# Selector table expanded on chip from a compact input, with the host-side array preparation folded into the entry function

A Trainium2 kernel in raw Bass, reviewed for correctness before it was run.

## The reference

~~~python
import numpy as np
import jax
import jax.numpy as jnp
def _softmax(x, axis=-1):
    return jax.nn.softmax(x, axis=axis)
def _gelu(x):
    return jax.nn.gelu(x, approximate=True)
def _silu(x):
    return jax.nn.silu(x)
def _sigmoid(x):
    return jax.nn.sigmoid(x)
def _layernorm(x, axis=-1, eps=1e-05):
    m = jnp.mean(x, axis=axis, keepdims=True)
    v = jnp.var(x, axis=axis, keepdims=True)
    return (x - m) / jnp.sqrt(v + eps)
def _scatter_add(tgt, idx, src, axis=0):
    return tgt.at[idx].add(src)
def _segment_sum(src, seg, n):
    return jax.ops.segment_sum(src, seg, n)
kernel_name = 'mk_vit_tower_postln_d1_tok_img768_r4_ef3a3f'
def setup_inputs(seed: int=0):
    np.random.seed(seed)
    _w = jnp.asarray
    def _rec_inputs():
        import jax
        import jax.numpy as jnp
        _rk = jax.random.key(seed)
        x = -0.000356955 + 1 * jax.random.normal(jax.random.fold_in(_rk, 1), (32, 3, 64, 64), jnp.float32)
        return x
    x = _rec_inputs()
    def _L0_tok_setup():
        import jax, jax.numpy as jnp
        import numpy as np
        PATCH = 16
        EMBED = 192
        IN_DIM = PATCH * PATCH * 3
        def extract_patches(x, p):
            B, C, H, Wd = x.shape
            h, w = (H // p, Wd // p)
            xr = x.reshape(B, C, h, p, w, p)
            xr = xr.transpose(0, 2, 4, 3, 5, 1)
            return xr.reshape(B, h * w, p * p * C)
        key = jax.random.key(seed)
        kx, kw, kb = jax.random.split(key, 3)
        x = jax.random.normal(kx, (128, 3, 224, 224), dtype=jnp.float32)
        bound = 1.0 / np.sqrt(IN_DIM)
        W = jax.random.uniform(kw, (EMBED, IN_DIM), jnp.float32, -bound, bound)
        b = jax.random.uniform(kb, (EMBED,), jnp.float32, -bound, bound)
        return {'x': x, 'W': W, 'b': b}
    _L0_tok_all = _L0_tok_setup()
    _L0_tok_in = {k: v for k, v in _L0_tok_all.items() if k in ('W', 'b')}
    del _L0_tok_all
    def _L0_attn_setup():
        import jax, jax.numpy as jnp
        import numpy as np
        L = 4
        D_MODEL = 192
        D_STATE = 16
        D_CONV = 4
        EXPAND = 2
        D_INNER = EXPAND * D_MODEL
        DT_RANK = (D_MODEL + 15) // 16
        B = 2
        T = 512
        LN_EPS = 1e-05
        def _layernorm(x, g, b):
            mu = jnp.mean(x, axis=-1, keepdims=True)
            var = jnp.mean(jnp.square(x - mu), axis=-1, keepdims=True)
            return (x - mu) * jax.lax.rsqrt(var + LN_EPS) * g + b
        def _mamba_layer(x, inw, convw, convb, xpw, dtw, dtb, A_log, Dp, outw):
            Tn = x.shape[1]
            xz = jnp.einsum('btd,ed->bte', x, inw)
            xin, z = jnp.split(xz, 2, axis=-1)
            xp = jnp.pad(xin, ((0, 0), (D_CONV - 1, 0), (0, 0)))
            xc = convb
            for k in range(D_CONV):
                xc = xc + xp[:, k:k + Tn, :] * convw[:, k]
            xc = jax.nn.silu(xc)
            dbl = jnp.einsum('bti,ei->bte', xc, xpw)
            dt, Bs, Cs = jnp.split(dbl, [DT_RANK, DT_RANK + D_STATE], axis=-1)
            dt = jax.nn.softplus(jnp.einsum('btr,dr->btd', dt, dtw) + dtb)
            A = -jnp.exp(A_log)
            dA = jnp.exp(jnp.einsum('btd,dn->btdn', dt, A))
            dBu = (dt * xc)[..., None] * Bs[:, :, None, :]
            def step(h, inp):
                dA_t, dBu_t, C_t = inp
                h = dA_t * h + dBu_t
                y = jnp.einsum('bdn,bn->bd', h, C_t)
                return (h, y)
            h0 = jnp.zeros((x.shape[0], D_INNER, D_STATE), x.dtype)
            _, ys = jax.lax.scan(step, h0, (jnp.swapaxes(dA, 0, 1), jnp.swapaxes(dBu, 0, 1), jnp.swapaxes(Cs, 0, 1)))
            y = jnp.swapaxes(ys, 0, 1) + xc * Dp
            y = y * jax.nn.silu(z)
            return jnp.einsum('bti,ei->bte', y, outw)
        key = jax.random.key(seed)
        ks = jax.random.split(key, 12)
        s = 0.02
        x = jax.random.normal(ks[0], (B, T, D_MODEL), dtype=jnp.float32)
        in_proj_w = jax.random.normal(ks[1], (L, 2 * D_INNER, D_MODEL), dtype=jnp.float32) * s
        conv_w = jax.random.normal(ks[2], (L, D_INNER, D_CONV), dtype=jnp.float32) * s
        conv_b = jnp.zeros((L, D_INNER), dtype=jnp.float32)
        x_proj_w = jax.random.normal(ks[3], (L, DT_RANK + 2 * D_STATE, D_INNER), dtype=jnp.float32) * s
        dt_proj_w = jax.random.normal(ks[4], (L, D_INNER, DT_RANK), dtype=jnp.float32) * s
        dt_proj_b = jax.random.normal(ks[5], (L, D_INNER), dtype=jnp.float32) * 0.1
        A_log = jnp.log(jnp.broadcast_to(jnp.arange(1, D_STATE + 1, dtype=jnp.float32), (L, D_INNER, D_STATE)))
        D_param = jnp.ones((L, D_INNER), dtype=jnp.float32)
        out_proj_w = jax.random.normal(ks[6], (L, D_MODEL, D_INNER), dtype=jnp.float32) * s
        ln_g = jnp.ones((L, D_MODEL), dtype=jnp.float32)
        ln_b = jnp.zeros((L, D_MODEL), dtype=jnp.float32)
        return {'x': x, 'in_proj_w': in_proj_w, 'conv_w': conv_w, 'conv_b': conv_b, 'x_proj_w': x_proj_w, 'dt_proj_w': dt_proj_w, 'dt_proj_b': dt_proj_b, 'A_log': A_log, 'D_param': D_param, 'out_proj_w': out_proj_w, 'ln_g': ln_g, 'ln_b': ln_b}
    _L0_attn_all = _L0_attn_setup()
    _L0_attn_in = {k: v for k, v in _L0_attn_all.items() if k in ('in_proj_w', 'conv_w', 'conv_b', 'x_proj_w', 'dt_proj_w', 'dt_proj_b', 'A_log', 'D_param', 'out_proj_w', 'ln_g', 'ln_b')}
    del _L0_attn_all
    def _L0_ffn_setup():
        import jax, jax.numpy as jnp
        import numpy as np
        B, S, H, F, E, TOP_K = (4, 512, 192, 768, 8, 2)
        key = jax.random.key(seed)
        ks = jax.random.split(key, 6)
        x = jax.random.normal(ks[0], (B, S, H), dtype=jnp.float32)
        Wr = jax.random.normal(ks[1], (E, H), dtype=jnp.float32) * 0.02
        Wi = jax.random.normal(ks[2], (E, F, H), dtype=jnp.float32) * 0.02
        bi = jnp.zeros((E, F), dtype=jnp.float32)
        Wo = jax.random.normal(ks[3], (E, H, F), dtype=jnp.float32) * 0.02
        bo = jnp.zeros((E, H), dtype=jnp.float32)
        return {'x': x, 'Wr': Wr, 'Wi': Wi, 'bi': bi, 'Wo': Wo, 'bo': bo}
    _L0_ffn_all = _L0_ffn_setup()
    _L0_ffn_in = {k: v for k, v in _L0_ffn_all.items() if k in ('Wr', 'Wi', 'bi', 'Wo', 'bo')}
    del _L0_ffn_all
    return {'x': x, 'L0_tok_W': _L0_tok_in['W'], 'L0_tok_b': _L0_tok_in['b'], 'L0_attn_in_proj_w': _L0_attn_in['in_proj_w'], 'L0_attn_conv_w': _L0_attn_in['conv_w'], 'L0_attn_conv_b': _L0_attn_in['conv_b'], 'L0_attn_x_proj_w': _L0_attn_in['x_proj_w'], 'L0_attn_dt_proj_w': _L0_attn_in['dt_proj_w'], 'L0_attn_dt_proj_b': _L0_attn_in['dt_proj_b'], 'L0_attn_A_log': _L0_attn_in['A_log'], 'L0_attn_D_param': _L0_attn_in['D_param'], 'L0_attn_out_proj_w': _L0_attn_in['out_proj_w'], 'L0_attn_ln_g': _L0_attn_in['ln_g'], 'L0_attn_ln_b': _L0_attn_in['ln_b'], 'L0_ffn_Wr': _L0_ffn_in['Wr'], 'L0_ffn_Wi': _L0_ffn_in['Wi'], 'L0_ffn_bi': _L0_ffn_in['bi'], 'L0_ffn_Wo': _L0_ffn_in['Wo'], 'L0_ffn_bo': _L0_ffn_in['bo']}
def reference(x, L0_tok_W, L0_tok_b, L0_attn_in_proj_w, L0_attn_conv_w, L0_attn_conv_b, L0_attn_x_proj_w, L0_attn_dt_proj_w, L0_attn_dt_proj_b, L0_attn_A_log, L0_attn_D_param, L0_attn_out_proj_w, L0_attn_ln_g, L0_attn_ln_b, L0_ffn_Wr, L0_ffn_Wi, L0_ffn_bi, L0_ffn_Wo, L0_ffn_bo):
    import jax
    import jax.numpy as jnp
    def _L0_tok_ref(x, W, b):
        import jax, jax.numpy as jnp
        import numpy as np
        PATCH = 16
        EMBED = 192
        IN_DIM = PATCH * PATCH * 3
        def extract_patches(x, p):
            B, C, H, Wd = x.shape
            h, w = (H // p, Wd // p)
            xr = x.reshape(B, C, h, p, w, p)
            xr = xr.transpose(0, 2, 4, 3, 5, 1)
            return xr.reshape(B, h * w, p * p * C)
        patches = extract_patches(x, PATCH)
        return jnp.einsum('bnd,ed->bne', patches, W) + b
    def _L0_attn_ref(x, in_proj_w, conv_w, conv_b, x_proj_w, dt_proj_w, dt_proj_b, A_log, D_param, out_proj_w, ln_g, ln_b):
        import jax, jax.numpy as jnp
        import numpy as np
        L = 4
        D_MODEL = 192
        D_STATE = 16
        D_CONV = 4
        EXPAND = 2
        D_INNER = EXPAND * D_MODEL
        DT_RANK = (D_MODEL + 15) // 16
        B = 2
        T = 512
        LN_EPS = 1e-05
        def _layernorm(x, g, b):
            mu = jnp.mean(x, axis=-1, keepdims=True)
            var = jnp.mean(jnp.square(x - mu), axis=-1, keepdims=True)
            return (x - mu) * jax.lax.rsqrt(var + LN_EPS) * g + b
        def _mamba_layer(x, inw, convw, convb, xpw, dtw, dtb, A_log, Dp, outw):
            Tn = x.shape[1]
            xz = jnp.einsum('btd,ed->bte', x, inw)
            xin, z = jnp.split(xz, 2, axis=-1)
            xp = jnp.pad(xin, ((0, 0), (D_CONV - 1, 0), (0, 0)))
            xc = convb
            for k in range(D_CONV):
                xc = xc + xp[:, k:k + Tn, :] * convw[:, k]
            xc = jax.nn.silu(xc)
            dbl = jnp.einsum('bti,ei->bte', xc, xpw)
            dt, Bs, Cs = jnp.split(dbl, [DT_RANK, DT_RANK + D_STATE], axis=-1)
            dt = jax.nn.softplus(jnp.einsum('btr,dr->btd', dt, dtw) + dtb)
            A = -jnp.exp(A_log)
            dA = jnp.exp(jnp.einsum('btd,dn->btdn', dt, A))
            dBu = (dt * xc)[..., None] * Bs[:, :, None, :]
            def step(h, inp):
                dA_t, dBu_t, C_t = inp
                h = dA_t * h + dBu_t
                y = jnp.einsum('bdn,bn->bd', h, C_t)
                return (h, y)
            h0 = jnp.zeros((x.shape[0], D_INNER, D_STATE), x.dtype)
            _, ys = jax.lax.scan(step, h0, (jnp.swapaxes(dA, 0, 1), jnp.swapaxes(dBu, 0, 1), jnp.swapaxes(Cs, 0, 1)))
            y = jnp.swapaxes(ys, 0, 1) + xc * Dp
            y = y * jax.nn.silu(z)
            return jnp.einsum('bti,ei->bte', y, outw)
        for l in range(L):
            residual = x
            h = _mamba_layer(x, in_proj_w[l], conv_w[l], conv_b[l], x_proj_w[l], dt_proj_w[l], dt_proj_b[l], A_log[l], D_param[l], out_proj_w[l])
            h = _layernorm(h, ln_g[l], ln_b[l])
            x = h + residual
        return x
    def _L0_ffn_ref(x, Wr, Wi, bi, Wo, bo):
        import jax, jax.numpy as jnp
        import numpy as np
        B, S, H, F, E, TOP_K = (4, 512, 192, 768, 8, 2)
        xf = x.reshape(-1, x.shape[-1])
        router_logits = jnp.einsum('th,eh->te', xf, Wr)
        topk_vals, topk_idx = jax.lax.top_k(router_logits, TOP_K)
        routing_weights = jax.nn.softmax(topk_vals, axis=-1)
        h = jnp.einsum('th,efh->etf', xf, Wi) + bi[:, None, :]
        h = jax.nn.gelu(h, approximate=False)
        expert_out = jnp.einsum('etf,ehf->eth', h, Wo) + bo[:, None, :]
        expert_out = jnp.transpose(expert_out, (1, 0, 2))
        gathered = jnp.take_along_axis(expert_out, topk_idx[:, :, None], axis=1)
        out = jnp.einsum('tk,tkh->th', routing_weights, gathered)
        return out.reshape(x.shape)
    h = _L0_tok_ref(x, L0_tok_W, L0_tok_b)
    h = _layernorm(h + _L0_attn_ref(h, L0_attn_in_proj_w, L0_attn_conv_w, L0_attn_conv_b, L0_attn_x_proj_w, L0_attn_dt_proj_w, L0_attn_dt_proj_b, L0_attn_A_log, L0_attn_D_param, L0_attn_out_proj_w, L0_attn_ln_g, L0_attn_ln_b), axis=-1)
    h = _layernorm(h + _L0_ffn_ref(h, L0_ffn_Wr, L0_ffn_Wi, L0_ffn_bi, L0_ffn_Wo, L0_ffn_bo), axis=-1)
    return h
_drawn_inputs = setup_inputs
def setup_inputs(seed=0):
    import zlib
    import numpy as np
    out = dict(_drawn_inputs(seed))
    spreads = {'L0_attn_conv_b': (0.0, 0.1),
     'L0_attn_D_param': (1.0, 0.2),
     'L0_attn_ln_g': (1.0, 0.2),
     'L0_attn_ln_b': (0.0, 0.1),
     'L0_ffn_bi': (0.0, 0.393),
     'L0_ffn_bo': (0.0, 0.1)}
    factors = {'L0_attn_x_proj_w': 8.0,
     'L0_attn_dt_proj_w': 64.0,
     'L0_attn_dt_proj_b': 8.0,
     'L0_attn_A_log': 56.334}
    for name, (base, spread) in spreads.items():
        noise = np.random.default_rng([zlib.crc32(name.encode()), seed]).standard_normal(out[name].shape)
        drawn = base * np.exp(spread * noise) if base else spread * noise
        out[name] = jnp.asarray(drawn.astype(out[name].dtype))
    for name, factor in factors.items():
        out[name] = (out[name] * factor).astype(out[name].dtype)
    return out
~~~

## The kernel before

This version passed the check below.

Parts that the change does not touch are left out, as marked.

~~~python
import concourse.bass as bass
from concourse import mybir
from contextlib import ExitStack
import numpy as np
LAYERS = 4
D = 192
DI = 384
NST = 16
RANK = 12
KCONV = 4
T = 16
B = 32
G = 2
GB = B // G
GT = GB * T
NTOK = B * T
C = DI // 128
DK = D // 2
PATCH = 768
PC = PATCH // 128
EPS = 1e-5
A_LOG_MAX = 80.0
PAIRS = NST // 2
UNITS = PAIRS * C
RUNS = LAYERS * G
E = 8
F = 768
FC = F // 128
TC = NTOK // 128
SM_CONVW, SM_CONVB, SM_DTB, SM_DP = 0, 4, 5, 6
SM = 7
def tower_program(nc, patches, tok_w, tok_b, in_w, xp_w, dt_w, out_w, lngb, smalls, a_log,
                  wr, wi, bi, wo, bo, eye, sel, iota8, out):
    fp32 = mybir.dt.float32
    bf16 = mybir.dt.bfloat16
    u32 = mybir.dt.uint32
    ALU = mybir.AluOpType
    ACT = mybir.ActivationFunctionType
    RA, RH, RC, RCB = 6, 4, 4, 3
    ctx = ExitStack()
    with ctx:
        def sb(name, shape, dt=fp32):
            return ctx.enter_context(nc.sbuf_tensor(name, shape, dt))
        def pb(name, shape, dt=fp32):
            return ctx.enter_context(nc.psum_tensor(name, shape, dt))
        def sem(name):
            return ctx.enter_context(nc.semaphore(name))
        ident = sb("ident", [128, 128])
        sel_sb = sb("sel_sb", [128, 2 * NST, 128], bf16)
        hg = sb("hg", [128, 2, FC, NTOK])
        pat_sb = hg[:, 0, :, :]
        dA = hg[:, 1, 0:RA, :]
        tokw_sb = sb("tokw_sb", [128, PC, D])
        tokb_sb = sb("tokb_sb", [128, D])
        sm_sb = sb("sm_sb", [128, LAYERS, C, SM])
        alog_sb = sb("alog_sb", [128, LAYERS, C, NST])
        acap_sb = sb("acap_sb", [128, LAYERS, C, NST])
        ea_sb = sb("ea_sb", [128, LAYERS, C, NST])
        na_sb = sb("na_sb", [128, LAYERS, C, NST])
        lngb_sb = sb("lngb_sb", [128, LAYERS, 2, D])
        inw_sb = sb("inw_sb", [DK, 2, 2 * DI])
        xpw_sb = sb("xpw_sb", [128, C, 128])
        dtw_sb = sb("dtw_sb", [RANK, DI])
        outw_sb = sb("outw_sb", [128, C, D])
        zeros = sb("zeros", [128, 512], bf16)
        h0 = sb("h0", [128, G, 2, D])
        xres = sb("xres", [128, G, 2, D])
        resb = sb("resb", [128, G, 2, D])
        xT = sb("xT", [DK, G, 2, GT])
        acc = sb("acc", [128, C, GT])
        xc = sb("xc", [128, G, C, GT])
        sz = sb("sz", [128, G, C, GT])
        dtlow = sb("dtlow", [RANK, GT])
        BC = sb("BC", [128, G, GT], bf16)
        rem = sb("rem", [128, GT])
        rem2 = sb("rem2", [128, GT])
        absx = sb("absx", [128, C, GT])
        xdt = sb("xdt", [128, C, GT])
        raw = sb("raw", [128, C + 1, GT])
        zexp = sb("zexp", [128, C, GT])
        lnw = sb("lnw", [128, C, GT])
        wm1 = sb("wm1", [128, C, GT])
        lp = sb("lp", [128, C, GT])
        dt = sb("dt", [128, G, C, GT])
        u = sb("u", [128, G, C, GT])
        hs = sb("hs", [128, RH, 2 * GT])
        hC = sb("hC", [128, RC, 2 * GT])
        Cb = sb("Cb", [128, RCB, 2 * GT])
        ys = sb("ys", [128, C, GT])
        yg = sb("yg", [128, C, GT])
# ... lines 91 to 96 left out
        nrmg = sb("nrmg", [128, 2, D])
        iota_sb = sb("iota_sb", [128, E])
        wr_sb = sb("wr_sb", [DK, 2, E])
        bo_sb = sb("bo_sb", [E, D])
        bi_sb = sb("bi_sb", [128, E, FC])
        wi_sb = sb("wi_sb", [DK, 2, 2, F])
        wo_sb = sb("wo_sb", [128, 2, FC, D])
        hsum = sb("hsum", [128, TC, D])
        fst = sb("fst", [128, TC, 6])
        fmv = sb("fmv", [128, TC, 2])
        fvpe = sb("fvpe", [128, TC])
        frstd = sb("frstd", [128, TC])
        hh = sb("hh", [128, TC, D])
        hT = sb("hT", [DK, 2, NTOK])
        top = sb("top", [128, TC, 8])
        topi = sb("topi", [128, TC, 8], u32)
        topf = sb("topf", [128, TC, 8])
        gap = sb("gap", [128, TC])
        egap = sb("egap", [128, TC])
        den = sb("den", [128, TC])
        wtop = sb("wtop", [128, 2, TC])
        gw = sb("gw", [128, TC, E])
        gw2 = sb("gw2", [128, TC, E])
        gate = sb("gate", [128, TC, E])
        gateT = sb("gateT", [E, NTOK])
        facc = sb("facc", [128, TC, D])
        fout = sb("fout", [128, TC, D])
        psY = pb("psY", [128, 2, 512])
        psB = pb("psB", [128, 2, 512])
        psD = pb("psD", [128, 2, 512])
        psC = pb("psC", [128, 512])
        psS = pb("psS", [128, 512])
        def Y(c):
            return psY[:, c // 2, (c % 2) * GT:(c % 2 + 1) * GT]
        def half(i):
            return psS[:, i * GT:(i + 1) * GT]
        def bt(ap):
            return ap.rearrange("p (b t) -> p b t", t=T)
        ld_const, ld_tok, ld_sm = sem("ld_const"), sem("ld_tok"), sem("ld_sm")
        ld_pre, ld_post = sem("ld_pre"), sem("ld_post")
        zeros_set, dA_zero, mhalf_set, acap_done = sem("zeros_set"), sem("dA_zero"), sem("mhalf_set"), sem("acap_done")
        ea_done, na_done = sem("ea_done"), sem("na_done")
        tok_mm, tok_done, h0_done = sem("tok_mm"), sem("tok_done"), sem("h0_done")
        xT_mm, xT_done = sem("xT_mm"), sem("xT_done")
        in_mm = sem("in_mm")
        conv0, conv1, conv2, conv3 = sem("conv0"), sem("conv1"), sem("conv2"), sem("conv3")
        z_done, xc_done = sem("z_done"), sem("xc_done")
        xp_mm, dtlow_done, bch = sem("xp_mm"), sem("dtlow_done"), sem("bch")
        rem_done, bcm, rem2_done, bcl = sem("rem_done"), sem("bcm"), sem("rem2_done"), sem("bcl")
        dt_mm, abs_done, xdt_done, raw_done = sem("dt_mm"), sem("abs_done"), sem("xdt_done"), sem("raw_done")
        zexp_done, lnw_done, wm1_done = sem("zexp_done"), sem("lnw_done"), sem("wm1_done")
        lpa, lpb, lpc = sem("lpa"), sem("lpb"), sem("lpc")
        dt_done, u_done = sem("dt_done"), sem("u_done")
        B_mm, C_mm, Cb_done = sem("B_mm"), sem("C_mm"), sem("Cb_done")
        dA_done, mul_done, scan_done, hC_done, y_mm = (sem("dA_done"), sem("mul_done"), sem("scan_done"),
                                                       sem("hC_done"), sem("y_mm"))
        y_zero = sem("y_zero")
        ys_done, yg_done, out_mm, bst_done, mv_done = (sem("ys_done"), sem("yg_done"), sem("out_mm"),
                                                       sem("bst_done"), sem("mv_done"))
        vpe_done, rstd_done, resb_done, nrm_done, nrmg_done, x_done = (
            sem("vpe_done"), sem("rstd_done"), sem("resb_done"), sem("nrm_done"), sem("nrmg_done"), sem("x_done"))
        out_done = sem("out_done")
        ld_ffn, ld_wi, ld_wo = sem("ld_ffn"), [sem("ld_wi0"), sem("ld_wi1")], [sem("ld_wo0"), sem("ld_wo1")]
        hsum_done, fst_done, fmv_done = sem("hsum_done"), sem("fst_done"), sem("fmv_done")
        fvpe_done, frstd_done, hh_done = sem("fvpe_done"), sem("frstd_done"), sem("hh_done")
        hT_mm, hT_done, logit_mm = sem("hT_mm"), sem("hT_done"), sem("logit_mm")
        top_done, topi_done, gap_done, egap_done = (sem("top_done"), sem("topi_done"), sem("gap_done"),
                                                    sem("egap_done"))
        topf_done, den_done, w1_done, w2_done = sem("topf_done"), sem("den_done"), sem("w1_done"), sem("w2_done")
        gw_done, gate_done, gateT_mm, gateT_done = (sem("gw_done"), sem("gate_done"), sem("gateT_mm"),
                                                    sem("gateT_done"))
        bo_mm, facc_done = sem("bo_mm"), sem("facc_done")
        up_mm, gelu_done, down_mm = sem("up_mm"), sem("gelu_done"), sem("down_mm")
        fin_done = sem("fin_done")
        LDPRE, LDPOST = 3 * 16, 1 * 16
        with nc.Block() as block:
            @block.sync
            def _(sp):
                sp.dma_start(tokw_sb[:, :, :], tok_w).then_inc(ld_tok, 16)
                for j in range(PC):
                    sp.dma_start(pat_sb[:, j, :], patches[:, j, :]).then_inc(ld_tok, 16)
                sp.dma_start(tokb_sb[:, :], tok_b).then_inc(ld_const, 16)
                sp.dma_start(ident[:, :], eye).then_inc(ld_const, 16)
                sp.dma_start(sel_sb[:, :, :], sel).then_inc(ld_const, 16)
                sp.dma_start(sm_sb[:, :, :, :], smalls).then_inc(ld_sm, 16)
                sp.dma_start(alog_sb[:, :, :, :], a_log).then_inc(ld_sm, 16)
                sp.dma_start(lngb_sb[:, :, :, :], lngb).then_inc(ld_sm, 16)
                def load_pre(l):
                    if l:
                        sp.wait_ge(dt_mm, 2 * 2 * l)
                    sp.dma_start(inw_sb[:, :, :], in_w[l]).then_inc(ld_pre, 16)
                    sp.dma_start(xpw_sb[:, :, :], xp_w[l]).then_inc(ld_pre, 16)
                    sp.dma_start(dtw_sb[:, :], dt_w[l]).then_inc(ld_pre, 16)
                def load_post(l):
                    if l:
                        sp.wait_ge(out_mm, 2 * l)
                    sp.dma_start(outw_sb[:, :, :], out_w[l]).then_inc(ld_post, 16)
                load_pre(0)
                load_post(0)
                sp.dma_start(iota_sb[:, :], iota8).then_inc(ld_ffn, 16)
                sp.dma_start(wr_sb[:, :, :], wr).then_inc(ld_ffn, 16)
                sp.dma_start(bo_sb[:, :], bo).then_inc(ld_ffn, 16)
                sp.dma_start(bi_sb[:, :, :], bi).then_inc(ld_ffn, 16)
                for e in range(2):
                    sp.dma_start(wi_sb[:, e, :, :], wi[e]).then_inc(ld_wi[e], 16)
                    sp.dma_start(wo_sb[:, e, :, :], wo[e]).then_inc(ld_wo[e], 16)
                for l in range(1, LAYERS):
                    load_pre(l)
                    load_post(l)
            @block.tensor
            def _(pe):
                def tok(g):
                    if g:
                        pe.wait_ge(xT_done, g)
                    pe.wait_ge(ld_tok, 16 * (1 + PC))
                    for j in range(2):
                        lo = g * GT + j * 128
                        for k in range(PC):
                            mm = pe.matmul(psS[:, j * D:(j + 1) * D], pat_sb[:, k, lo:lo + 128], tokw_sb[:, k, :],
                                           start=(k == 0), stop=(k == PC - 1))
                    mm.then_inc(tok_mm, 1)
                def transposes(q, g):
                    pe.wait_ge(x_done, q + 1)
                    if q < 2:
                        pe.wait_ge(h0_done, q + 1)
# ... lines 222 to 227 left out
                    for h in range(2):
                        for k in range(2):
                            mm = pe.matmul(half(h), inw_sb[:, k, (e + h) * 128:(e + h + 1) * 128], xT[:, g, k, :],
                                           start=(k == 0), stop=(k == 1))
                    mm.then_inc(in_mm, 1)
                def pre_a(s, g, l):
                    pe.wait_ge(ld_pre, LDPRE * (l + 1))
                    pe.wait_ge(xT_done, s + 1)
                    in_proj(g, 0)
                def pre_b(s, g):
                    pe.wait_ge(raw_done, 2 * s + 1)
                    in_proj(g, 2)
                def pre_c(s, g):
                    pe.wait_ge(raw_done, 2 * s + 2)
                    in_proj(g, 4)
                def x_proj(s, g):
                    pe.wait_ge(xc_done, s + 1)
                    pe.wait_ge(z_done, s + 1)
                    for c in range(C):
                        mm = pe.matmul(half(0), xpw_sb[:, c, :], xc[:, g, c, :], start=(c == 0), stop=(c == C - 1))
                    mm.then_inc(xp_mm, 1)
                def dt_proj_a(s):
                    pe.wait_ge(dtlow_done, s + 1)
                    pe.wait_ge(rem_done, s + 1)
                    for c in range(2):
                        mm = pe.matmul(half(c), dtw_sb[:, c * 128:(c + 1) * 128], dtlow[:, :], start=True, stop=True)
                    mm.then_inc(dt_mm, 1)
                def dt_proj_b(s):
                    pe.wait_ge(xdt_done, C * s + 2)
                    pe.matmul(half(0), dtw_sb[:, 256:384], dtlow[:, :], start=True, stop=True).then_inc(dt_mm, 1)
                def out_proj(s, l):
                    pe.wait_ge(yg_done, s + 1)
                    pe.wait_ge(ld_post, LDPOST * (l + 1))
                    pe.wait_ge(xdt_done, C * min(s + 2, RUNS))
                    for j in range(2):
                        for c in range(C):
                            mm = pe.matmul(psS[:, j * D:(j + 1) * D], yg[:, c, j * 128:(j + 1) * 128], outw_sb[:, c, :],
                                           start=(c == 0), stop=(c == C - 1))
                    mm.then_inc(out_mm, 1)
                def broadcast(s, g, p):
                    n = PAIRS * s + p
                    if p == 0:
                        pe.wait_ge(bcl, s + 1)
                    if n >= 2:
                        pe.wait_ge(mul_done, C * (n - 1))
                    for i in range(2):
                        mm = pe.matmul(psB[:, n % 2, i * GT:(i + 1) * GT], sel_sb[:, 2 * p + i, :], BC[:, g, :],
                                       start=True, stop=True)
                    mm.then_inc(B_mm, 1)
                    if n >= 1:
                        pe.wait_ge(Cb_done, n)
                    for i in range(2):
                        mm = pe.matmul(psC[:, i * GT:(i + 1) * GT], sel_sb[:, NST + 2 * p + i, :], BC[:, g, :],
                                       start=True, stop=True)
                    mm.then_inc(C_mm, 1)
                def y_clear(s):
                    if s:
                        pe.wait_ge(ys_done, C * s)
                    for i in range(2):
                        pe.matmul(psY[:, i, :], zeros[:, 0:128], zeros[:, :], start=True, stop=False,
                                  skip_group_check=True)
                def y_sum(s, k):
                    n = UNITS * s + k
                    pe.wait_ge(hC_done, n + 1)
                    for i in range(2):
                        mm = pe.matmul(Y(k % C), ident[:, :], hC[:, n % RC, i * GT:(i + 1) * GT],
                                       start=False, stop=(k >= UNITS - C and i == 1), skip_group_check=True)
                    mm.then_inc(y_mm, 1)
                pe.wait_ge(ld_const, 48)
                pe.wait_ge(zeros_set, 1)
                tok(0)
                transposes(0, 0)
                tok(1)
                transposes(1, 1)
                pe.wait_ge(xT_done, 2)
                pre_a(0, 0, 0)
                pre_b(0, 0)
                pre_c(0, 0)
                x_proj(0, 0)
                dt_proj_a(0)
                dt_proj_b(0)
                LAG = 3
                for s in range(RUNS):
                    l, g = s // 2, s % 2
                    for k in range(UNITS + LAG):
# ... lines 313 to 326 left out
                        if s + 1 < RUNS:
# ... lines 328 to 338 left out
                            if k == 19:
                                dt_proj_b(q)
                out_proj(RUNS - 1, LAYERS - 1)
            @block.scalar
            def _(act):
                def xT_copy(q, g):
                    act.wait_ge(xT_mm, q + 1)
                    act.activation(xT[:, g, :, :], psS[0:DK, :].rearrange("p (k n) -> p k n", k=2),
                                   ACT.Copy).then_inc(xT_done, 1)
                def raw_copy(s, i):
                    act.wait_ge(in_mm, 3 * s + i + 1)
# ... lines 350 to 352 left out
                    act.activation(raw[:, 2 * i:2 * i + 2, :], psS[:, :].rearrange("p (i n) -> p i n", i=2),
                                   ACT.Copy).then_inc(raw_done, 1)
                def conv_last_tap(s, l, c):
                    act.wait_ge(raw_done, 2 * s + c // 2 + 1)
# ... lines 357 to 366 left out
                    act.activation(sz[:, g, 1:3, :], psS[:, :].rearrange("p (i n) -> p i n", i=2),
                                   ACT.Silu).then_inc(z_done, 1)
                def x_proj_out(s, g):
                    act.wait_ge(xp_mm, s + 1)
                    act.activation(dtlow[:, :], psS[0:RANK, 0:GT], ACT.Copy).then_inc(dtlow_done, 1)
                    act.activation(BC[:, g, :], half(0), ACT.Copy).then_inc(bch, 1)
                def dt_bias(s, l, c):
                    act.wait_ge(dt_mm, 2 * s + c // 2 + 1)
                    if c == 0 and s > 0:
                        act.wait_ge(dt_done, s)
                    act.activation(xdt[:, c, :], half(c % 2), ACT.Identity,
                                   bias=sm_sb[:, l, c, SM_DTB:SM_DTB + 1]).then_inc(xdt_done, 1)
                def softplus_exp(s):
                    act.wait_ge(xdt_done, C * (s + 1))
                    if s:
                        act.wait_ge(lpc, s)
                    act.activation(absx[:, :, :], xdt[:, :, :], ACT.Abs).then_inc(abs_done, 1)
                    act.wait_ge(abs_done, s + 1)
                    act.activation(zexp[:, :, :], absx[:, :, :], ACT.Exp, scale=-1.0).then_inc(zexp_done, 1)
                def softplus_ln(s):
                    act.wait_ge(zexp_done, s + 1)
                    act.activation(lnw[:, :, :], zexp[:, :, :], ACT.Ln, bias=1.0).then_inc(lnw_done, 1)
                def decay(s, l, g, k):
                    p, c = k // C, k % C
                    n = UNITS * s + k
                    if k == 0:
                        act.wait_ge(dt_done, s + 1)
                    if n >= RA:
                        act.wait_ge(scan_done, n - RA + 1)
                    for i in range(2):
                        st = 2 * p + i
                        a = act.activation(bt(dA[:, n % RA, i * GT:(i + 1) * GT])[:, :, 1:T],
                                           bt(dt[:, g, c, :])[:, :, 1:T], ACT.Exp,
                                           scale=na_sb[:, l, c, st:st + 1])
                    a.then_inc(dA_done, 1)
                def C_copy(s, p):
                    n = PAIRS * s + p
                    act.wait_ge(C_mm, n + 1)
                    if n >= RCB:
                        act.wait_ge(hC_done, C * (n - RCB + 1))
                    act.activation(Cb[:, n % RCB, :], psC[:, :], ACT.Copy).then_inc(Cb_done, 1)
                act.wait_ge(ld_sm, 48)
                act.wait_ge(acap_done, 1)
                act.activation(ea_sb[:, :, :, :], acap_sb[:, :, :, :], ACT.Exp).then_inc(ea_done, 1)
                act.wait_ge(ea_done, 1)
                act.activation(na_sb[:, :, :, :], ea_sb[:, :, :, :], ACT.Copy, scale=-1.0).then_inc(na_done, 1)
                xT_copy(0, 0)
                xT_copy(1, 1)
                raw_copy(0, 0)
                raw_copy(0, 1)
                for c in range(C):
                    conv_last_tap(0, 0, c)
                silus(0, 0)
                x_proj_out(0, 0)
                for c in range(C):
                    dt_bias(0, 0, c)
                softplus_exp(0)
                softplus_ln(0)
                act.wait_ge(na_done, 1)
                act.wait_ge(dA_zero, 1)
                for s in range(RUNS):
                    l, g = s // 2, s % 2
                    q = s + 1
                    for k in range(UNITS):
                        if k == 0:
                            C_copy(s, 0)
                        decay(s, l, g, k)
                        if k % C == 1 and k // C + 1 < PAIRS:
                            C_copy(s, k // C + 1)
                        if q < RUNS:
                            ql, qg = q // 2, q % 2
                            if s > 0 and k == 8:
                                xT_copy(q, qg)
                            if k == 10:
                                raw_copy(q, 0)
                                conv_last_tap(q, ql, 0)
                                conv_last_tap(q, ql, 1)
                            if k == 12:
                                raw_copy(q, 1)
                                conv_last_tap(q, ql, 2)
                            if k == 14:
                                silus(q, qg)
                            if k == 16:
# ... lines 450 to 460 left out
            def _(dve):
# ... lines 462 to 489 left out
                def softplus_end(s, g):
# ... lines 491 to 493 left out
                    dve.wait_ge(lpc, s + 1)
                    dve.scalar_tensor_tensor(dt[:, g, :, :], xdt[:, :, :], 0.0, lnw[:, :, :], ALU.max,
                                             ALU.add).then_inc(dt_done, 1)
                    dve.wait_ge(dt_done, s + 1)
                    dve.tensor_tensor(u[:, g, :, :], dt[:, g, :, :], xc[:, g, :, :], ALU.mult).then_inc(u_done, 1)
                def mul(s, g, k):
                    p, c = k // C, k % C
# ... lines 501 to 507 left out
                    dve.tensor_tensor(psD[:, n % 2, :].rearrange("p (i n) -> p i n", i=2),
                                      u[:, g, c:c + 1, :].to_broadcast([128, 2, GT]),
                                      psB[:, (PAIRS * s + p) % 2, :].rearrange("p (i n) -> p i n", i=2),
                                      ALU.mult).then_inc(mul_done, 1)
# ... lines 512 to 536 left out
                def norm_apply(s, l, g):
# ... lines 538 to 542 left out
                    dve.tensor_tensor(nrmg[:, :, :], nrm[:, :, :],
                                      lngb_sb[:, l, 0:1, :].to_broadcast([128, 2, D]), ALU.mult).then_inc(nrmg_done, 1)
                    dve.wait_ge(nrmg_done, s + 1)
                    dve.wait_ge(resb_done, s + 1)
                    dve.tensor_tensor(xres[:, g, :, :], nrmg[:, :, :], resb[:, g, :, :], ALU.add).then_inc(x_done, 1)
                dve.memset(zeros[:, :], 0.0).then_inc(zeros_set, 1)
                dve.memset(dA[:, :, :], 0.0).then_inc(dA_zero, 1)
                dve.wait_ge(ld_const, 48)
                dve.wait_ge(ld_sm, 48)
                dve.tensor_scalar(acap_sb[:, :, :, :], alog_sb[:, :, :, :], A_LOG_MAX, None,
                                  ALU.min).then_inc(acap_done, 1)
                tok_out(0)
# ... lines 555 to 593 left out
                s = RUNS - 1
                gate_a(s, LAYERS - 1, 1)
                gate_b(s, 1)
                norm_stats(s)
                norm_apply(s, LAYERS - 1, 1)
            @block.gpsimd
            def _(pool):
                pool.memset(mhalf[:, :], -0.5).then_inc(mhalf_set, 1)
                def res_bias(s, l, g):
                    pool.wait_ge(x_done, s + 1)
                    pool.tensor_tensor(resb[:, g, :, :], xres[:, g, :, :],
                                       lngb_sb[:, l, 1:2, :].to_broadcast([128, 2, D]), ALU.add).then_inc(resb_done, 1)
                def rstd_pow(s):
                    pool.wait_ge(mv_done, 2 * (s + 1))
                    if s:
                        pool.wait_ge(rstd_done, s)
                    pool.tensor_scalar(vpe[:, :], mv[:, :, 1], EPS, None, ALU.add).then_inc(vpe_done, 1)
                    pool.wait_ge(vpe_done, s + 1)
                    pool.tensor_tensor(rstd[:, :], vpe[:, :], mhalf[:, 0:2], ALU.pow).then_inc(rstd_done, 1)
# ... lines 613 to 643 left out
        RU = len(up)
        def down(j):
            return psD[:, j // 2, (j % 2) * D:(j % 2 + 1) * D]
        with nc.Block() as block:
            @block.sync
            def _(sp):
                for e in range(2, E):
                    sp.wait_ge(up_mm, FC * (e - 1))
                    sp.dma_start(wi_sb[:, e % 2, :, :], wi[e]).then_inc(ld_wi[e % 2], 16)
                    sp.wait_ge(down_mm, 2 * (e - 1))
                    sp.dma_start(wo_sb[:, e % 2, :, :], wo[e]).then_inc(ld_wo[e % 2], 16)
                sp.wait_ge(fin_done, TC)
                sp.dma_start(out.rearrange("(j p) d -> p j d", p=128), fout[:, :, :]).then_inc(out_done, 16)
                sp.wait_ge(out_done, 16)
            @block.tensor
            def _(pe):
# ... lines 660 to 672 left out
                def up_proj(e):
                    pe.wait_ge(ld_wi[e % 2], 16 * (e // 2 + 1))
                    for f in range(FC):
                        n = FC * e + f
                        if n >= RU:
                            pe.wait_ge(gelu_done, n - RU + 1)
# ... lines 679 to 682 left out
                def down_proj(e):
                    pe.wait_ge(ld_wo[e % 2], 16 * (e // 2 + 1))
                    pe.wait_ge(gelu_done, FC * (e + 1))
                    for j in range(TC):
                        if j % 2 == 0:
                            pe.wait_ge(facc_done, TC * e + j + 2)
                        for f in range(FC):
                            mm = pe.matmul(down(j), hg[:, e % 2, f, j * 128:(j + 1) * 128], wo_sb[:, e % 2, f, :],
                                           start=(f == 0), stop=(f == FC - 1))
                        if j % 2:
                            mm.then_inc(down_mm, 1)
# ... lines 694 to 707 left out
            def _(act):
                for k in range(2):
                    act.wait_ge(hT_mm, k + 1)
                    act.activation(hT[:, k, :], psB[0:DK, k, :], ACT.Copy).then_inc(hT_done, 1)
                act.wait_ge(gap_done, 1)
                act.activation(egap[:, :], gap[:, :], ACT.Exp).then_inc(egap_done, 1)
                def gelu(e):
                    for f in range(FC):
                        n = FC * e + f
                        act.wait_ge(up_mm, n + 1)
                        if e >= 2 and f == 0:
# ... lines 719 to 722 left out
                act.wait_ge(gateT_mm, 1)
                act.activation(gateT[:, :], psS[0:E, :], ACT.Copy).then_inc(gateT_done, 1)
                for e in range(1, E):
                    gelu(e)
            @block.vector
            def _(dve):
# ... lines 729 to 744 left out
                for j in range(TC):
                    dve.max(top[:, j, :], psC[:, j * E:(j + 1) * E]).then_inc(top_done, 1)
                for j in range(TC):
                    dve.wait_ge(top_done, j + 1)
                    dve.max_index(topi[:, j, :], top[:, j, :], psC[:, j * E:(j + 1) * E]).then_inc(topi_done, 1)
                dve.tensor_tensor(gap[:, :], top[:, :, 1], top[:, :, 0], ALU.subtract).then_inc(gap_done, 1)
                dve.wait_ge(topi_done, TC)
                dve.tensor_copy(topf[:, :, :], topi[:, :, :]).then_inc(topf_done, 1)
                dve.wait_ge(egap_done, 1)
                dve.tensor_scalar(den[:, :], egap[:, :], 1.0, None, ALU.add).then_inc(den_done, 1)
                dve.wait_ge(den_done, 1)
                dve.reciprocal(wtop[:, 0, :], den[:, :]).then_inc(w1_done, 1)
                dve.wait_ge(w1_done, 1)
                dve.tensor_tensor(wtop[:, 1, :], egap[:, :], wtop[:, 0, :], ALU.mult).then_inc(w2_done, 1)
                dve.wait_ge(w2_done, 1)
                dve.wait_ge(topf_done, 1)
                dve.wait_ge(ld_ffn, 64)
                for i, dst in enumerate((gw, gw2)):
                    for j in range(TC):
                        dve.tensor_scalar(dst[:, j, :], iota_sb[:, :], topf[:, j, i:i + 1], wtop[:, i, j:j + 1],
                                          ALU.is_equal, ALU.mult).then_inc(gw_done, 1)
                dve.wait_ge(gw_done, 2 * TC)
                dve.tensor_tensor(gate[:, :, :], gw[:, :, :], gw2[:, :, :], ALU.add).then_inc(gate_done, 1)
                dve.wait_ge(bo_mm, 1)
                dve.wait_ge(hh_done, TC)
                for j in range(TC):
                    dve.tensor_tensor(facc[:, j, :], down(j), hh[:, j, :], ALU.add).then_inc(facc_done, 1)
                for e in range(E):
                    for j in range(TC):
                        dve.wait_ge(down_mm, 2 * e + j // 2 + 1)
                        dve.wait_ge(facc_done, TC * e + j + 1)
                        dve.scalar_tensor_tensor(facc[:, j, :], down(j), gate[:, j, e:e + 1], facc[:, j, :],
                                                 ALU.mult, ALU.add).then_inc(facc_done, 1)
                norm(1, facc, fout, (facc_done, TC * (E + 1)), fin_done)
            @block.gpsimd
            def _(pool):
                for i in range(2):
                    pool.wait_ge(fmv_done, TC * (i + 1))
                    pool.tensor_scalar(fvpe[:, :], fmv[:, :, 1], EPS, None, ALU.add).then_inc(fvpe_done, 1)
                    pool.wait_ge(fvpe_done, i + 1)
                    pool.tensor_tensor(frstd[:, :], fvpe[:, :], mhalf[:, :], ALU.pow).then_inc(frstd_done, 1)
def lay_out(i):
    f = np.float32
    a = {}
    x = np.asarray(i["x"])
    p = 16
    pt = x.reshape(B, 3, 4, p, 4, p).transpose(0, 2, 4, 3, 5, 1).reshape(NTOK, PATCH)
    def rows(m, k):
        n = m.shape[-1]
        return np.ascontiguousarray(m.reshape(k, -1, n).transpose(1, 0, 2))
    a["patches"] = rows(pt.T, PC)
    a["tok_w"] = rows(np.asarray(i["L0_tok_W"]).T, PC)
    a["tok_b"] = np.repeat(np.asarray(i["L0_tok_b"])[None], 128, 0)
    g = lambda n: np.asarray(i["L0_attn_" + n])
    a["in_w"] = np.stack([rows(g("in_proj_w")[l].T, 2) for l in range(LAYERS)])
    xp = g("x_proj_w")
    bc = xp[:, RANK:RANK + 2 * NST]
    z = np.zeros((LAYERS, 32 - RANK, DI), f)
    xpx = np.concatenate([xp[:, :RANK], z, bc, bc, bc], 1)
    a["xp_w"] = np.stack([rows(xpx[l].T, C) for l in range(LAYERS)])
    a["dt_w"] = np.ascontiguousarray(g("dt_proj_w").transpose(0, 2, 1))
    a["out_w"] = np.stack([rows(g("out_proj_w")[l].T, C) for l in range(LAYERS)])
    a["lngb"] = np.repeat(np.stack([g("ln_g"), g("ln_b")], 1)[None], 128, 0)
    sm = np.concatenate([g("conv_w"), g("conv_b")[..., None], g("dt_proj_b")[..., None], g("D_param")[..., None]], -1)
    a["smalls"] = np.ascontiguousarray(sm.reshape(LAYERS, C, 128, SM).transpose(2, 0, 1, 3))
    a["a_log"] = np.ascontiguousarray(g("A_log").reshape(LAYERS, C, 128, NST).transpose(2, 0, 1, 3))
    h = lambda n: np.asarray(i["L0_ffn_" + n])
    a["wr"] = rows(h("Wr").T, 2)
    a["wi"] = np.stack([rows(h("Wi")[e].T, 2) for e in range(E)])
    a["bi"] = np.ascontiguousarray(h("bi").reshape(E, FC, 128).transpose(2, 0, 1))
    a["wo"] = np.stack([rows(h("Wo")[e].T, FC) for e in range(E)])
    a["bo"] = h("bo")
    import ml_dtypes
    a["iota8"] = np.repeat(np.arange(E, dtype=f)[None], 128, 0)
    a["eye"] = np.eye(128, dtype=f)
    s = np.zeros((128, 2 * NST, 128), ml_dtypes.bfloat16)
    for k in range(32, 128):
        s[k, (k - 32) % (2 * NST), :] = 1
    a["sel"] = s
    return {k: np.ascontiguousarray(v) for k, v in a.items()}
_ORDER = ["patches", "tok_w", "tok_b", "in_w", "xp_w", "dt_w", "out_w", "lngb", "smalls", "a_log",
          "wr", "wi", "bi", "wo", "bo", "eye", "sel", "iota8"]
def build(arrays):
    import concourse.bacc as _bacc
    nc = _bacc.Bacc("TRN2", target_bir_lowering=False, num_devices=1)
    args = [nc.dram_tensor(n, arrays[n].shape, mybir.dt.from_np(arrays[n].dtype), kind="ExternalInput").ap()
            for n in _ORDER]
    o = nc.dram_tensor("out_0_dram", (NTOK, D), mybir.dt.float32, kind="ExternalOutput").ap()
    tower_program(nc, *args, o)
    return nc
def kernel(**inputs):
    from concourse.bass_utils import run_bass_kernel_spmd as _run
    arrays = lay_out(inputs)
    nc = build(arrays)
    r = _run(nc, [arrays], core_ids=[0])
    return r.results[0]["out_0_dram"].reshape(B, T, D)
~~~

## The change

The change replaces the large bf16 selector tensor that was loaded from DRAM with a small fp32 table `selc` of [128, 32]. The Scalar engine expands that table once into `sel_sb` with a broadcast copy, and the tensor engine waits for the copy before its first B/C broadcast matmul. The host layout code is rewritten into `kernel`: a `rows` helper handles leading layer and expert axes, and the inputs get explicit DRAM names. The arithmetic of the tower is meant to stay the same, with less data to load at the start.

~~~diff
--- before.py
+++ after.py
@@ -1,8 +1,7 @@
 import concourse.bass as bass
 from concourse import mybir
 from contextlib import ExitStack
-import numpy as np
 LAYERS = 4
 D = 192
 DI = 384
 NST = 16
@@ -45,8 +44,9 @@
             return ctx.enter_context(nc.psum_tensor(name, shape, dt))
         def sem(name):
             return ctx.enter_context(nc.semaphore(name))
         ident = sb("ident", [128, 128])
+        selc = sb("selc", [128, 2 * NST])
         sel_sb = sb("sel_sb", [128, 2 * NST, 128], bf16)
         hg = sb("hg", [128, 2, FC, NTOK])
         pat_sb = hg[:, 0, :, :]
         dA = hg[:, 1, 0:RA, :]
@@ -134,8 +134,9 @@
             return ap.rearrange("p (b t) -> p b t", t=T)
         ld_const, ld_tok, ld_sm = sem("ld_const"), sem("ld_tok"), sem("ld_sm")
         ld_pre, ld_post = sem("ld_pre"), sem("ld_post")
         zeros_set, dA_zero, mhalf_set, acap_done = sem("zeros_set"), sem("dA_zero"), sem("mhalf_set"), sem("acap_done")
+        sel_done = sem("sel_done")
         ea_done, na_done = sem("ea_done"), sem("na_done")
         tok_mm, tok_done, h0_done = sem("tok_mm"), sem("tok_done"), sem("h0_done")
         xT_mm, xT_done = sem("xT_mm"), sem("xT_done")
         in_mm = sem("in_mm")
@@ -176,9 +177,9 @@
                 for j in range(PC):
                     sp.dma_start(pat_sb[:, j, :], patches[:, j, :]).then_inc(ld_tok, 16)
                 sp.dma_start(tokb_sb[:, :], tok_b).then_inc(ld_const, 16)
                 sp.dma_start(ident[:, :], eye).then_inc(ld_const, 16)
-                sp.dma_start(sel_sb[:, :, :], sel).then_inc(ld_const, 16)
+                sp.dma_start(selc[:, :], sel).then_inc(ld_const, 16)
                 sp.dma_start(sm_sb[:, :, :, :], smalls).then_inc(ld_sm, 16)
                 sp.dma_start(alog_sb[:, :, :, :], a_log).then_inc(ld_sm, 16)
                 sp.dma_start(lngb_sb[:, :, :, :], lngb).then_inc(ld_sm, 16)
                 def load_pre(l):
@@ -265,8 +266,10 @@
                                            start=(c == 0), stop=(c == C - 1))
                     mm.then_inc(out_mm, 1)
                 def broadcast(s, g, p):
                     n = PAIRS * s + p
+                    if n == 0:
+                        pe.wait_ge(sel_done, 1)
                     if p == 0:
                         pe.wait_ge(bcl, s + 1)
                     if n >= 2:
                         pe.wait_ge(mul_done, C * (n - 1))
@@ -404,8 +407,11 @@
                     act.wait_ge(C_mm, n + 1)
                     if n >= RCB:
                         act.wait_ge(hC_done, C * (n - RCB + 1))
                     act.activation(Cb[:, n % RCB, :], psC[:, :], ACT.Copy).then_inc(Cb_done, 1)
+                act.wait_ge(ld_const, 48)
+                act.activation(sel_sb[:, :, :], selc[:, :].rearrange("p (n o) -> p n o", o=1)
+                               .to_broadcast([128, 2 * NST, 128]), ACT.Copy).then_inc(sel_done, 1)
                 act.wait_ge(ld_sm, 48)
                 act.wait_ge(acap_done, 1)
                 act.activation(ea_sb[:, :, :, :], acap_sb[:, :, :, :], ACT.Exp).then_inc(ea_done, 1)
                 act.wait_ge(ea_done, 1)
@@ -782,59 +788,56 @@
                     pool.wait_ge(fmv_done, TC * (i + 1))
                     pool.tensor_scalar(fvpe[:, :], fmv[:, :, 1], EPS, None, ALU.add).then_inc(fvpe_done, 1)
                     pool.wait_ge(fvpe_done, i + 1)
                     pool.tensor_tensor(frstd[:, :], fvpe[:, :], mhalf[:, :], ALU.pow).then_inc(frstd_done, 1)
-def lay_out(i):
-    f = np.float32
-    a = {}
-    x = np.asarray(i["x"])
-    p = 16
-    pt = x.reshape(B, 3, 4, p, 4, p).transpose(0, 2, 4, 3, 5, 1).reshape(NTOK, PATCH)
-    def rows(m, k):
-        n = m.shape[-1]
-        return np.ascontiguousarray(m.reshape(k, -1, n).transpose(1, 0, 2))
-    a["patches"] = rows(pt.T, PC)
-    a["tok_w"] = rows(np.asarray(i["L0_tok_W"]).T, PC)
-    a["tok_b"] = np.repeat(np.asarray(i["L0_tok_b"])[None], 128, 0)
-    g = lambda n: np.asarray(i["L0_attn_" + n])
-    a["in_w"] = np.stack([rows(g("in_proj_w")[l].T, 2) for l in range(LAYERS)])
-    xp = g("x_proj_w")
-    bc = xp[:, RANK:RANK + 2 * NST]
-    z = np.zeros((LAYERS, 32 - RANK, DI), f)
-    xpx = np.concatenate([xp[:, :RANK], z, bc, bc, bc], 1)
-    a["xp_w"] = np.stack([rows(xpx[l].T, C) for l in range(LAYERS)])
-    a["dt_w"] = np.ascontiguousarray(g("dt_proj_w").transpose(0, 2, 1))
-    a["out_w"] = np.stack([rows(g("out_proj_w")[l].T, C) for l in range(LAYERS)])
-    a["lngb"] = np.repeat(np.stack([g("ln_g"), g("ln_b")], 1)[None], 128, 0)
-    sm = np.concatenate([g("conv_w"), g("conv_b")[..., None], g("dt_proj_b")[..., None], g("D_param")[..., None]], -1)
-    a["smalls"] = np.ascontiguousarray(sm.reshape(LAYERS, C, 128, SM).transpose(2, 0, 1, 3))
-    a["a_log"] = np.ascontiguousarray(g("A_log").reshape(LAYERS, C, 128, NST).transpose(2, 0, 1, 3))
-    h = lambda n: np.asarray(i["L0_ffn_" + n])
-    a["wr"] = rows(h("Wr").T, 2)
-    a["wi"] = np.stack([rows(h("Wi")[e].T, 2) for e in range(E)])
-    a["bi"] = np.ascontiguousarray(h("bi").reshape(E, FC, 128).transpose(2, 0, 1))
-    a["wo"] = np.stack([rows(h("Wo")[e].T, FC) for e in range(E)])
-    a["bo"] = h("bo")
-    import ml_dtypes
-    a["iota8"] = np.repeat(np.arange(E, dtype=f)[None], 128, 0)
-    a["eye"] = np.eye(128, dtype=f)
-    s = np.zeros((128, 2 * NST, 128), ml_dtypes.bfloat16)
-    for k in range(32, 128):
-        s[k, (k - 32) % (2 * NST), :] = 1
-    a["sel"] = s
-    return {k: np.ascontiguousarray(v) for k, v in a.items()}
 _ORDER = ["patches", "tok_w", "tok_b", "in_w", "xp_w", "dt_w", "out_w", "lngb", "smalls", "a_log",
           "wr", "wi", "bi", "wo", "bo", "eye", "sel", "iota8"]
-def build(arrays):
+def kernel(**inputs):
+    import numpy as _np
     import concourse.bacc as _bacc
+    from concourse import mybir as _mybir
+    from concourse.bass_utils import run_bass_kernel_spmd as _run
+    def rows(m, k):
+        m = m.reshape(m.shape[:-2] + (k, m.shape[-2] // k, m.shape[-1]))
+        return _np.moveaxis(m, -3, -2)
+    def on_all(m):
+        return _np.repeat(m[None], 128, 0)
+    i = {n: _np.asarray(v) for n, v in inputs.items()}
+    at = {n[len("L0_attn_"):]: v for n, v in i.items() if n.startswith("L0_attn_")}
+    ff = {n[len("L0_ffn_"):]: v for n, v in i.items() if n.startswith("L0_ffn_")}
+    a = {}
+    side = int(T ** 0.5)
+    p = i["x"].shape[-1] // side
+    pt = i["x"].reshape(B, 3, side, p, side, p).transpose(0, 2, 4, 3, 5, 1).reshape(NTOK, PATCH)
+    a["patches"] = rows(pt.T, PC)
+    a["tok_w"] = rows(i["L0_tok_W"].T, PC)
+    a["tok_b"] = on_all(i["L0_tok_b"])
+    a["in_w"] = rows(at["in_proj_w"].transpose(0, 2, 1), 2)
+    xp = at["x_proj_w"]
+    bc = xp[:, RANK:]
+    pad = _np.zeros((LAYERS, 2 * NST - RANK, DI), xp.dtype)
+    a["xp_w"] = rows(_np.concatenate([xp[:, :RANK], pad, bc, bc, bc], 1).transpose(0, 2, 1), C)
+    a["dt_w"] = at["dt_proj_w"].transpose(0, 2, 1)
+    a["out_w"] = rows(at["out_proj_w"].transpose(0, 2, 1), C)
+    a["lngb"] = on_all(_np.stack([at["ln_g"], at["ln_b"]], 1))
+    small = _np.concatenate([at["conv_w"], at["conv_b"][..., None], at["dt_proj_b"][..., None],
+                             at["D_param"][..., None]], -1)
+    a["smalls"] = small.reshape(LAYERS, C, 128, SM).transpose(2, 0, 1, 3)
+    a["a_log"] = at["A_log"].reshape(LAYERS, C, 128, NST).transpose(2, 0, 1, 3)
+    a["wr"] = rows(ff["Wr"].T, 2)
+    a["wi"] = rows(ff["Wi"].transpose(0, 2, 1), 2)
+    a["bi"] = ff["bi"].reshape(E, FC, 128).transpose(2, 0, 1)
+    a["wo"] = rows(ff["Wo"].transpose(0, 2, 1), FC)
+    a["bo"] = ff["bo"]
+    a["iota8"] = on_all(_np.arange(E, dtype=_np.float32))
+    a["eye"] = _np.eye(128, dtype=_np.float32)
+    a["sel"] = _np.concatenate([_np.zeros((32, 32), _np.float32)] + 3 * [_np.eye(32, dtype=_np.float32)], 0)
     nc = _bacc.Bacc("TRN2", target_bir_lowering=False, num_devices=1)
-    args = [nc.dram_tensor(n, arrays[n].shape, mybir.dt.from_np(arrays[n].dtype), kind="ExternalInput").ap()
-            for n in _ORDER]
-    o = nc.dram_tensor("out_0_dram", (NTOK, D), mybir.dt.float32, kind="ExternalOutput").ap()
-    tower_program(nc, *args, o)
-    return nc
-def kernel(**inputs):
-    from concourse.bass_utils import run_bass_kernel_spmd as _run
-    arrays = lay_out(inputs)
-    nc = build(arrays)
+    arrays, args = {}, []
+    for n in _ORDER:
+        arrays[f"in_{n}_dram"] = _np.ascontiguousarray(a[n])
+        args.append(nc.dram_tensor(f"in_{n}_dram", a[n].shape, _mybir.dt.from_np(a[n].dtype),
+                                   kind="ExternalInput").ap())
+    args.append(nc.dram_tensor("out_0_dram", (NTOK, D), _mybir.dt.float32, kind="ExternalOutput").ap())
+    tower_program(nc, *args)
     r = _run(nc, [arrays], core_ids=[0])
     return r.results[0]["out_0_dram"].reshape(B, T, D)
~~~

## The check

The check is the build for the chip, then a run in the instruction-level simulator with its race detector on. The run must end, and the outputs must be finite and agree with the reference within bounds. The ways it can end:

A. it passes
B. a data race: two accesses to the same memory (SBUF, PSUM or DRAM) that nothing orders, a PSUM bank conflict among them
C. a semaphore race: a wait that different increments can meet, or an increment or clear that is not ordered with a wait and can change what the wait sees
D. deadlock or hang: instructions wait on each other for ever, whether the build finds the cycle, the simulator stops, or the run times out
E. NaN or inf turns up in an output or on the way
F. wrong values: finite, but they differ from the reference by more than the check allows
G. a read of memory that was never written or still holds another tile's data, or an access out of bounds
H. the build refuses the kernel: no space, an operand or instruction that the hardware rules do not allow, or a check of the builder such as low-precision accumulation
I. the chip stops the program with an error

## The review, before the run

**Selector buffers.** `selc` is written by one DMA, `sp.dma_start(selc[:, :], sel).then_inc(ld_const, 16)`. It is read by one instruction on the Scalar engine, placed after `act.wait_ge(ld_const, 48)`. Three DMAs increment `ld_const` (`tokb_sb`, `ident`, `selc`), so 48 is the full total and no partial mixture can satisfy it. The Vector and tensor engines wait on the same total.

`sel_sb` now has one writer, the activation that ends in `.then_inc(sel_done, 1)`. Its reader is `broadcast`, which takes `pe.wait_ge(sel_done, 1)` when `n == 0`. With n = PAIRS * s + p, that is the first call if calls run in order of s and p, and the PE queue keeps later calls behind it. No shown code writes `sel_sb` again. The two matmuls in `broadcast` are the only visible readers.

**Deadlock.** The new wait is the first item in the Scalar stream. The DMAs it needs are issued by SP with no wait ahead of them. `load_pre(0)` and `load_post(0)` also skip their waits. PE reaches `sel_done` after the stage-0 work, which needs Scalar output that comes after the copy in the same stream. There is no cycle.

**Counts.** `sel_done` is incremented once and waited for at 1. No other count changes. There are roughly 96 semaphores against the 256 on the core, of which some are reserved.

**Space.** `selc` costs 128 bytes per partition. The declared tensors sum to about 203,000 bytes, with a guess for the six omitted lines. The Trainium skill's SBUF page gives about 208 KiB usable, or 212,992 bytes. It fits.

**Operand form.** `rearrange("p (n o) -> p n o", o=1)` gives [128, 32, 1], and `to_broadcast([128, 2 * NST, 128])` sets the last step to 0. The existing code broadcasts a size-one dimension the same way for `u` and `lngb_sb`. The output is 32 × 128 = 4096 contiguous bf16 elements, all written, so no NaN remains for PE to read. fp32 to bf16 through an activation copy is already used for `BC`. The values are 0 and 1, so the cast is exact.

**Selector contents.** The old table set `s[k, (k - 32) % 32, :] = 1` for k from 32 to 127. The new one stacks a 32×32 zero block and three 32×32 identities, giving the same 128×32 pattern. Rows 0 to 31 stay zero, so the dt rows of `BC` are still masked.

**Host layouts.** `rows` reshapes to (..., k, r, n), and `moveaxis(-3, -2)` yields (..., r, k, n), which equals the old `transpose(1, 0, 2)`.
- `in_w` is [4, 96, 2, 768], `out_w` [4, 128, 3, 192], `wi` [8, 96, 2, 768] and `wo` [8, 128, 6, 192], all as before.
- `xp_w` has 12 + 20 + 96 = 128 rows. The pad `2 * NST - RANK` is 20, and `xp[:, RANK:]` is the same 32 rows as the old slice.
- `side = int(T ** 0.5)` is 4 and `p` is 64 // 4 = 16, so the patch order is unchanged.
- `smalls`, `a_log`, `bi`, `lngb` and `dt_w` keep their axes.
- Every array is fp32, made contiguous before the run. The keys `in_{n}_dram` match the DRAM tensor names.
- `args` follows `_ORDER`, with the output appended last, matching the signature.

**Timing.** The constant load shrinks from 1 MiB to 16 KiB, so `ld_const` may complete earlier. Consumers still use their explicit waits, and the Scalar engine gains an ordering edge. No PSUM access is added.

**Least trusted place.** The module-level `import numpy as np` is gone. Any use of `np` in an omitted line of `tower_program` would raise at build time. None of the visible body uses it, and the old uses all sit in `lay_out`. Second is the zero-step innermost dimension of the activation input, which is an ordinary access pattern.

Chances: A 0.94, B 0.01, C 0.005, D 0.01, E 0.005, F 0.01, G 0.005, H 0.01, I 0.005.

Forecast: A

## The result

The version passed the check.

## Which parts matter

Each of these was run through the same check:

- the change without its part at lines 180 to 180 (from `sp.dma_start(sel_sb[:, :, :], sel).then_inc(ld_const, 16)`) of the kernel before: was refused by the build ("AssertionError: in_.size() = 4096, out.size() = 524288 in_.shape = (128, 32), out.shape = (128, 32, 128) /   line 841, in kernel: tower_program(nc, *args) /   line 174, in tower_program: @block.sync")

## Why

The selector table used to arrive as a [128, 32, 128] bf16 DRAM tensor. It now arrives as fp32 [128, 32] and is expanded once on the Scalar engine. Each risky place is closed by a line.

**Load into `selc`.** The one writer is `sp.dma_start(selc[:, :], sel).then_inc(ld_const, 16)`. The one reader stands behind `act.wait_ge(ld_const, 48)`. Three DMAs raise `ld_const`, each by 16, so 48 needs all three to finish. A wait for 32 would have been a slip: as the Trainium skill's page "DMA: Bandwidth & Descriptors" explains, part counts from several DMAs in flight on one semaphore do not tell which bytes have landed (not run here).

**Expansion into `sel_sb`.** The activation writes all 32 × 128 = 4096 elements of every partition, so nothing is left unwritten. `pe.wait_ge(sel_done, 1)` stands in `broadcast` under `if n == 0:`, ahead of both matmuls that read `sel_sb`. One increment meets one wait. Later calls follow in the PE queue, and no line shown writes `sel_sb` again.

**No cycle.** The copy is the first work in the Scalar stream. Its DMAs stand in the SP stream before any wait. The PE wait for `sel_done` stands after PE's stage-0 work. The added wait therefore depends only on loads that wait for nothing.

**Values.** Rows 0 to 31 of the new `sel` are zero, and three 32×32 identities fill rows 32 to 127. Entry (k, (k − 32) % 32) is 1, as in the old loop, and 0 and 1 are exact in bf16. Had the zero block been stacked last, the shape would still fit, but the rows of `BC` that hold the dt part would have entered the sums as finite wrong values (not run).

**Host arrays.** `rows` turns (…, k·r, n) into (…, r, k, n), which is the old `transpose(1, 0, 2)` with leading axes kept. The pad `2 * NST - RANK` is 20, so `xp_w` keeps 12 + 20 + 96 = 128 rows. The argument order still comes from `_ORDER`, with the output last.

**Imports.** `np` is gone at module level. The pass shows that no line of `tower_program` that ran, omitted ones included, needed it.

**The part left out.** With the old line `sp.dma_start(sel_sb[:, :, :], sel).then_inc(ld_const, 16)` put back, the build refused the kernel: "AssertionError: in_.size() = 4096, out.size() = 524288". These are 128 × 32 and 128 × 32 × 128. So the redirected DMA is required by the new input shape, and this slip is caught before any simulation.

**Not settled.** No run removes either new wait. Before its first `broadcast` PE also waits for `xT_done`, which Scalar activations behind the copy increment, so `sel_done` is not the only wait that orders PE after the copy. No timing is shown, so the gain from loading 16 KiB in place of 1 MiB is not demonstrated.

## On a chip

The pass shows ordering and values in the simulator only; nothing shown gives a chip run, a time for the one-off expansion, or the gain from the smaller load. From the code, the new operation is a plain activation copy with a zero-step last input dimension and a bf16 output in SBUF. The bf16 output form was already used for `BC`; a zero-step innermost input on the Scalar engine appears nowhere else in the lines shown.

## The review in hindsight

The forecast was right. The deciding steps were the count of `ld_const` (three DMAs, 48 in all), the single `sel_done` increment against the wait at `n == 0`, and the row-by-row comparison of the old and new selector tables.

The place it trusted least, the removed `import numpy as np`, was a sound choice, since omitted lines could have used it; the pass closes it.

The space estimate is consistent with the code. It gives about 203,000 bytes per partition "with a guess for the six omitted lines". The declarations shown add up to 200,672 bytes, `selc` included, which leaves about 2,300 bytes of the estimate for those six lines. The conclusion holds against about 208 KiB, and the build did not refuse the kernel for space.

It says the existing code broadcasts "the same way for `u` and `lngb_sb`". Those are middle dimensions on Vector and GpSimd instructions, not the innermost dimension of a Scalar activation. The review did list the zero-step innermost dimension as its second doubt, so the point was not passed over.

## What to carry to other kernels

When an input is compacted and expanded on chip, the DMA destination must change together with the source shape; here the build compared the two sizes and refused the stale pairing. Then check what the build does not compare: that the expansion writes every element the reader uses, that the reader waits for the expansion and not just the load, and that the compact pattern equals the old one, its zero rows included. Where several DMAs in flight together share one semaphore, wait for their full total, because smaller counts do not say which data has landed.
